# A change to a kernel

A Trainium2 kernel in Tile for eight cores. Each change is traced through the code before it is run; then its result is given, and at the end why.

## The inputs

From the reference program:

~~~python
kernel_name = 'mk_rec_standalone_d1_rec_9885f0'
~~~

The reference program's inputs, by name, type and shape, before any split over the cores:

~~~text
r_inputs: bfloat16 [4096, 201, 64]
L0_rec_att_bn_gamma: bfloat16 [192]
L0_rec_att_bn_beta: bfloat16 [192]
L0_rec_att_bn_mean: bfloat16 [192]
L0_rec_att_bn_var: bfloat16 [192]
L0_rec_att_W1: bfloat16 [192, 128]
L0_rec_att_b1: bfloat16 [128]
L0_rec_att_W2: bfloat16 [128, 64]
L0_rec_att_b2: bfloat16 [64]
L0_rec_att_W3: bfloat16 [64, 1]
L0_rec_att_b3: bfloat16 [1]
L0_rec_din_bn_gamma: bfloat16 [128]
L0_rec_din_bn_beta: bfloat16 [128]
L0_rec_din_bn_mean: bfloat16 [128]
L0_rec_din_bn_var: bfloat16 [128]
L0_rec_din_W1: bfloat16 [128, 200]
L0_rec_din_b1: bfloat16 [200]
L0_rec_din_W2: bfloat16 [200, 80]
L0_rec_din_b2: bfloat16 [80]
L0_rec_f_W: bfloat16 [80, 1]
L0_rec_f_b: bfloat16 [1]
~~~

## The kernel

This version passes the check below.

~~~python
from contextlib import ExitStack
import concourse.tile as tile
from concourse import bass, mybir
from concourse import dve_ops
BF = mybir.dt.bfloat16
F32 = mybir.dt.float32
ALU = mybir.AluOpType
ACTF = mybir.ActivationFunctionType
ENG = mybir.EngineType
NB = 512
BLK = 32
NBLK = NB // BLK
SL = 50
IB = 25
NI = NBLK * IB
CH = 4
NCH = NI // CH
G = 2
EPS = 0.001
SLOPE = 0.0003
XTB = 7
BIG = 3.4028234663852886e38
def input_shard_spec():
    return {"r_inputs": (("core_a", "core_b", "hbm"), None, None)}
def col(v):
    return v.rearrange("(p o) -> p o", o=1)
def kernel(tc, ins, outs):
    nc = tc.nc
    x = ins["r_inputs"]
    P = {k[len("L0_rec_"):]: v for k, v in ins.items() if k != "r_inputs"}
    out = outs[0]
    with ExitStack() as es:
        es.enter_context(nc.allow_non_contiguous_dma(reason="small parameter vectors"))
        es.enter_context(nc.allow_low_precision(reason="bf16 activations"))
        cst = es.enter_context(tc.sbuf_pool(name="cst", bufs=1))
        xnp = es.enter_context(tc.sbuf_pool(name="xn", bufs=10))
        xtp = es.enter_context(tc.sbuf_pool(name="xt", bufs=XTB))
        h1p = es.enter_context(tc.sbuf_pool(name="h1", bufs=3))
        h2p = es.enter_context(tc.sbuf_pool(name="h2", bufs=9))
        aip = es.enter_context(tc.sbuf_pool(name="ai", bufs=2))
        map_ = es.enter_context(tc.sbuf_pool(name="ma", bufs=3))
        psp = es.enter_context(tc.psum_pool(name="psp", bufs=1))
        pa = [psp.tile([128, 512], F32, name=f"pa{r}") for r in range(2)]
        pb = psp.tile([128, 2, 512], F32, name="pb")
        p2 = [psp.tile([128, 512], F32, name=f"p2{q}") for q in range(2)]
        zw = psp.tile([128, 512], F32, name="zw")
        px = psp.tile([128, 512], F32, name="px")
        es.enter_context(tc.manual_schedule(engines={ENG.PE, ENG.Activation, ENG.DVE, ENG.Pool}))
        xn, xt = [None] * NBLK, [None] * NBLK
        def xsrc(k):
            return x[k * BLK:(k + 1) * BLK, 0:200, :].rearrange("b (j s) d -> b j (s d)", j=4)
        def load(k):
            xn[k] = xnp.tile([128, SL * 64], BF, name="xn")
            nc.sync.dma_start(out=xn[k][:], in_=xsrc(k))
        def flip(k):
            xt[k] = xtp.tile([128, IB, 128], BF, name="xt")
            nc.sync.dma_start_transpose(out=xt[k][:], in_=xn[k][:])
        def row(v):
            return v.rearrange("(o p) -> o p", o=1)
        def twice(v):
            return v.unsqueeze(0).to_broadcast([2] + list(v.shape))
        cuts = [0, 8, 16, IB]
        pieces = list(zip(cuts, cuts[1:]))
        xn0 = [cst.tile([128, b - a, 128], BF, name=f"xn0{a}") for a, b in pieces]
        xt0 = [cst.tile([128, b - a, 128], BF, name=f"xt0{a}") for a, b in pieces]
        def load0(q):
            a, b = pieces[q]
            nc.sync.dma_start(out=xn0[q][:].rearrange("p i q -> p (i q)"), in_=xsrc(0)[:, :, a * 128:b * 128])
        vgv = cst.tile([2, 192], BF, name="vgv")
        vbm = cst.tile([2, 192], BF, name="vbm")
        w1 = cst.tile([128, 3, 128], BF, name="w1")
        news = cst.tile([128, 4, 64], BF, name="news")
        b1 = cst.tile([65, 128], BF, name="b1")
        nc.scalar.dma_start(out=vgv[1:2, :], in_=row(P["att_bn_var"]))
        nc.gpsimd.dma_start(out=vgv[0:1, :], in_=row(P["att_bn_gamma"]))
        load0(0)
        for r in range(2):
            (nc.scalar if r else nc.sync).dma_start(out=w1[r * 64:(r + 1) * 64],
                                                    in_=P["att_W1"].rearrange("(c p) h -> p c h", p=64))
        nc.gpsimd.dma_start(out=vbm[0:1, :], in_=row(P["att_bn_beta"]))
        nc.gpsimd.dma_start(out=vbm[1:2, :], in_=row(P["att_bn_mean"]))
        load0(1)
        nc.sync.dma_start(out=news[:], in_=x[:, 200, :].rearrange("(n p) d -> p n d", p=128))
        load0(2)
        nc.scalar.preload_act_table_set("sigmoid_and_others")
        for k in range(1, XTB):
            load(k)
            if k > 1:
                flip(k - 1)
        ident = cst.tile([128, 128], BF, name="ident")
        nc.vector.memset(ident[:], 1.0)
        nc.gpsimd.affine_select(out=ident[:], in_=ident[:], compare_op=ALU.is_equal, fill=0.0, base=0,
                                pattern=[[-1, 128]], channel_multiplier=1)
        nc.gpsimd.dma_start(out=b1[64:65, :], in_=row(P["att_b1"]))
        half = cst.tile([128, 3], F32, name="half")
        nc.vector.memset(half[:], -0.5)
        mask = cst.tile([128, BLK], BF, name="mask")
        nc.vector.memset(mask[:], 1.0)
        newst = cst.tile([65, NB + BLK], BF, name="newst")
        nc.vector.memset(newst[0:64, NB:NB + BLK], 0.0)
        nc.vector.memset(newst[64:65, :], 1.0)
        def flip0(q, parts):
            o = 0
            for bank, n, copy in parts:
                pt = bank[:].bitcast(BF).rearrange("p (i q) -> p i q", q=128)
                for i in range(n):
                    nc.tensor.transpose(pt[:, i, :], xn0[q][:, o + i, :], ident[:])
                copy(out=xt0[q][:, o:o + n, :], in_=pt[:, 0:n, :])
                o += n
        pv = zw[:, 0:64].bitcast(BF)
        av = [cst.tile([128, 3, 2], F32, name=f"av{q}") for q in range(2)]
        def columns(v, q):
            for c in range(3):
                for r in range(2):
                    nc.tensor.transpose(pv[r * 64:(r + 1) * 64, 6 * q + 2 * c:6 * q + 2 * c + 2],
                                        v[:, c * 64:(c + 1) * 64], ident[0:2, 0:2])
            nc.vector.tensor_copy(out=av[q][:], in_=pv[:, 6 * q:6 * q + 6].rearrange("p (c q) -> p c q", q=2))
        columns(vgv, 0)
        ve = cst.tile([128, 3], F32, name="ve")
        nc.vector.tensor_scalar(out=ve[:], in0=av[0][:, :, 1], scalar1=EPS, scalar2=None, op0=ALU.add)
        rs_ = [cst.tile([128, 2], F32, name="rs0"), cst.tile([128, 1], F32, name="rs1")]
        nc.gpsimd.tensor_tensor(out=rs_[0][:], in0=ve[:, 0:2], in1=half[:, 0:2], op=ALU.pow)
        nc.gpsimd.tensor_tensor(out=rs_[1][:], in0=ve[:, 2:3], in1=half[:, 2:3], op=ALU.pow)
        flip0(0, [(px, 8, nc.scalar.copy)])
        wg = cst.tile([128, 2, 128], F32, name="wg")
        for c in (1, 0):
            nc.vector.tensor_scalar(out=wg[:, c, :], in0=w1[:, c, :], scalar1=av[0][:, c, 0:1], scalar2=None,
                                    op0=ALU.mult)
        columns(vbm, 1)
        tb = cst.tile([128, 128], F32, name="tb")
        nc.vector.tensor_scalar(out=tb[:], in0=wg[:, 1, :], scalar1=rs_[0][:, 1:2], scalar2=None, op0=ALU.mult)
        aw = cst.tile([128, 128], BF, name="aw")
        nc.vector.scalar_tensor_tensor(out=aw[:], in0=wg[:, 0, :], scalar=rs_[0][:, 0:1], in1=tb[:],
                                       op0=ALU.mult, op1=ALU.subtract)
        sc = cst.tile([64, 3], F32, name="sc")
        nc.vector.tensor_mul(out=sc[:, 0:2], in0=rs_[0][0:64, :], in1=av[0][0:64, 0:2, 0])
        nc.vector.tensor_mul(out=sc[:, 2:3], in0=rs_[1][0:64, :], in1=av[0][0:64, 2:3, 0])
        bw = cst.tile([65, 128], BF, name="bw")
        sh = cst.tile([64, 3], F32, name="sh")
        shb = cst.tile([64, 3], BF, name="shb")
        nc.vector.tensor_mul(out=sh[:], in0=sc[:], in1=av[1][0:64, :, 1])
        nc.vector.tensor_sub(out=shb[:], in0=av[1][0:64, :, 0], in1=sh[:])
        nc.vector.scalar_tensor_tensor(out=bw[0:64, :], in0=w1[0:64, 2, :], scalar=sc[:, 2:3], in1=tb[0:64, :],
                                       op0=ALU.mult, op1=ALU.add)
        i32 = cst.tile([128, 32], BF, name="i32")
        nc.gpsimd.tensor_add(out=i32[:], in0=ident[:, 0:32], in1=ident[:, 64:96])
        ind = cst.tile([128, CH, 32, 4], BF, name="ind")
        for i in range(CH):
            nc.gpsimd.tensor_copy(out=ind[:, i, :, :], in_=i32[:].unsqueeze(2).to_broadcast([128, 32, 4]))
        flip0(1, [(p2[1], 8, nc.vector.tensor_copy)])
        pn = p2[0][0:64, 0:256].bitcast(BF)
        for n in range(4):
            nc.tensor.transpose(pn[:, n * 128:(n + 1) * 128], news[:, n, :], ident[:])
        nc.scalar.copy(out=newst[0:64, 0:NB], in_=pn)
        w2 = cst.tile([128, 64], BF, name="w2")
        b2 = cst.tile([128, 1], BF, name="b2")
        w3 = cst.tile([128, 2], BF, name="w3")
        b3 = cst.tile([128, 1], BF, name="b3")
        nc.gpsimd.dma_start(out=w2[:], in_=P["att_W2"][:, :])
        for r in range(2):
            nc.gpsimd.dma_start(out=b2[r * 64:(r + 1) * 64, :], in_=col(P["att_b2"]))
        nc.gpsimd.memset(w3[:], 0.0)
        for r in range(2):
            nc.gpsimd.dma_start(out=w3[r * 64:(r + 1) * 64, r:r + 1], in_=P["att_W3"][:, :])
        nc.gpsimd.dma_start(out=b3[:], in_=P["att_b3"].rearrange("(o q) -> o q", o=1).to_broadcast([128, 1]))
        nc.gpsimd.affine_select(out=mask[:], in_=mask[:], compare_op=ALU.is_ge, fill=0.0, base=0,
                                pattern=[[-4, BLK]], channel_multiplier=1)
        nc.gpsimd.affine_select(out=mask[:], in_=mask[:], compare_op=ALU.is_ge, fill=0.0, base=3,
                                pattern=[[4, BLK]], channel_multiplier=-1)
        b2f = cst.tile([128, 1], F32, name="b2f")
        nc.gpsimd.tensor_copy(out=b2f[:], in_=b2[:])
        b3f = cst.tile([128, 1], F32, name="b3f")
        nc.gpsimd.tensor_copy(out=b3f[:], in_=b3[:])
        CCG = ((0, 1), (1, 4), (4, 10), (10, 16))
        ccx = [cst.tile([128, b - a, BLK * 4], F32, name=f"ccx{a}") for a, b in CCG]
        ce = [cst.tile([128, 4, 128], BF, name=f"ce{q}") for q in range(4)]
        pc = zw
        def cc_of(k):
            q = [q for q, (a, b) in enumerate(CCG) if a <= k < b][0]
            return ccx[q][:, k - CCG[q][0], :]
        def batch_part():
            for c in range(3):
                nc.tensor.matmul(p2[0][64:65, 256:384], shb[:, c:c + 1], w1[0:64, c, :], start=c == 0, stop=c == 2)
            nc.vector.tensor_add(out=bw[64:65, :], in0=p2[0][64:65, 256:384], in1=b1[64:65, :])
            nc.tensor.matmul(pc[:], bw[:], newst[:, 0:NB], start=True, stop=True)
            spread(0, nc.vector.tensor_copy)
        def spread(q, copy):
            a, b = CCG[q]
            copy(out=ccx[q][:].rearrange("h k (b j) -> h (k b) j", j=4),
                 in_=pc[:, a * BLK:b * BLK].unsqueeze(2).to_broadcast([128, (b - a) * BLK, 4]))
        def by_rows(q, copy):
            for k in range(4 * q, 4 * q + 4):
                for r in range(2):
                    nc.tensor.matmul(px[r * 64:(r + 1) * 64, (k - 4 * q) * 128:(k - 4 * q + 1) * 128],
                                     newst[:, k * BLK:k * BLK + 64], bw[:], start=True, stop=True)
            copy(out=ce[q][:].rearrange("p k h -> p (k h)"), in_=px[:])
        dv = cst.tile([64, 4, 2], BF, name="dv")
        d1 = cst.tile([64, 2, 200], BF, name="d1")
        db1 = cst.tile([65, 200], BF, name="db1")
        d2 = [cst.tile([101, 2, 80], BF, name=f"d2{q}") for q in range(2)]
        fw = [cst.tile([80, 1], BF, name=f"fw{q}") for q in range(2)]
        fb = cst.tile([1, 1], BF, name="fb")
        dvv = cst.tile([64, 2], F32, name="dvv")
        dsc = cst.tile([64, 2], F32, name="dsc")
        dsh = cst.tile([64, 2], F32, name="dsh")
        dshb = cst.tile([64, 2], BF, name="dshb")
        du = cst.tile([128, 200], BF, name="du")
        dn = cst.tile([65, 200], BF, name="dn")
        fbf = cst.tile([1, 1], F32, name="fbf")
        a1 = [cst.tile([101, 2, NB], BF, name=f"a1{q}") for q in range(2)]
        a2 = [cst.tile([80, NB], BF, name=f"a2{q}") for q in range(2)]
        y = cst.tile([1, NB], BF, name="y")
        def head_load():
            for q, n in enumerate(("gamma", "beta", "mean", "var")):
                nc.gpsimd.dma_start(out=dv[:, q, :], in_=P["din_bn_" + n].rearrange("(c p) -> p c", p=64))
            nc.gpsimd.dma_start(out=d1[:], in_=P["din_W1"].rearrange("(c p) h -> p c h", p=64))
            nc.gpsimd.dma_start(out=db1[64:65, :], in_=row(P["din_b1"]))
            nc.gpsimd.dma_start(out=d2[0][0:100], in_=P["din_W2"].rearrange("(c p) h -> p c h", p=100))
            nc.gpsimd.dma_start(out=d2[0][100:101, 0, :], in_=row(P["din_b2"]))
            nc.gpsimd.dma_start(out=fw[0][:], in_=P["f_W"][:, :])
            nc.gpsimd.dma_start(out=fb[:], in_=col(P["f_b"]))
        def head_fold():
            g = nc.gpsimd
            g.tensor_scalar(out=dvv[:], in0=dv[:, 3, :], scalar1=EPS, scalar2=1.0, op0=ALU.add, op1=ALU.mult)
            g.tensor_tensor(out=dsc[:], in0=dvv[:], in1=half[0:64, 0:2], op=ALU.pow)
            g.tensor_mul(out=dsc[:], in0=dsc[:], in1=dv[:, 0, :])
            g.tensor_mul(out=dsh[:], in0=dsc[:], in1=dv[:, 2, :])
            g.tensor_sub(out=dshb[:], in0=dv[:, 1, :], in1=dsh[:])
            g.tensor_scalar(out=du[0:64, :], in0=d1[:, 0, :], scalar1=dsc[:, 0:1], scalar2=1.0,
                            op0=ALU.mult, op1=ALU.mult)
            g.tensor_scalar(out=dn[0:64, :], in0=d1[:, 1, :], scalar1=dsc[:, 1:2], scalar2=1.0,
                            op0=ALU.mult, op1=ALU.mult)
            g.dma_start(out=du[64:128, :], in_=du[0:64, :])
            g.tensor_scalar(out=d2[1][0:100], in0=d2[0][0:100], scalar1=-1.0, scalar2=1.0, op0=ALU.mult, op1=ALU.mult)
            g.tensor_scalar(out=fw[1][:], in0=fw[0][:], scalar1=-1.0, scalar2=1.0, op0=ALU.mult, op1=ALU.mult)
            g.memset(a1[0][:, 0, :], 1.0)
            g.tensor_copy(out=fbf[:], in_=fb[:])
        def head_bias():
            for c in range(2):
                nc.tensor.matmul(px[64:65, 0:200], dshb[:, c:c + 1], d1[:, c, :], start=c == 0, stop=c == 1)
            nc.vector.tensor_add(out=dn[64:65, :], in0=px[64:65, 0:200], in1=db1[64:65, :])
        def leaky(o0, o1, z, dve):
            if dve:
                nc.vector.tensor_scalar(out=o0, in0=z, scalar1=0.0, scalar2=None, op0=ALU.max)
                nc.vector.tensor_scalar(out=o1, in0=z, scalar1=-SLOPE, scalar2=0.0, op0=ALU.mult, op1=ALU.max)
            else:
                nc.scalar.activation(out=o0, in_=z, func=ACTF.Relu)
                nc.scalar.activation(out=o1, in_=z, func=ACTF.Relu, scale=-SLOPE)
        def head(lo, hi, banks, dve=(False, False, False)):
            s, n = slice(lo, hi), hi - lo
            for m in range(2):
                ms = slice(m * 100, (m + 1) * 100)
                pd = banks[m][0:100, 0:n]
                nc.tensor.matmul(pd, dn[:, ms], newst[:, s], start=True, stop=False)
                nc.tensor.matmul(pd, du[:, ms], ust[:, s], start=False, stop=True)
                leaky(a1[0][0:100, m, s], a1[1][0:100, m, s], pd, dve[m])
                yield
            pd = banks[2][0:80, 0:n]
            nc.tensor.matmul(pd, d2[0][0:101, 0, :], a1[0][0:101, 0, s], start=True, stop=False)
            nc.tensor.matmul(pd, d2[1][0:100, 0, :], a1[1][0:100, 0, s], start=False, stop=False)
            nc.tensor.matmul(pd, d2[0][0:100, 1, :], a1[0][0:100, 1, s], start=False, stop=False)
            nc.tensor.matmul(pd, d2[1][0:100, 1, :], a1[1][0:100, 1, s], start=False, stop=True)
            leaky(a2[0][:, s], a2[1][:, s], pd, dve[2])
            yield
            pd = banks[3][0:1, 0:n]
            for q in range(2):
                nc.tensor.matmul(pd, fw[q][:], a2[q][:, s], start=q == 0, stop=q == 1)
            nc.scalar.activation(out=y[:, s], in_=pd, func=ACTF.Sigmoid, bias=fbf[:, 0:1])
        ust = cst.tile([128, NB], BF, name="ust")
        h1s, h2s, mas, ais = {}, {}, {}, {}
        def xt_ap(k, rs, i, n):
            if k:
                return xt[k][rs, i:i + n, :]
            q = [q for q, (a, b) in enumerate(pieces) if a <= i < b][0]
            return xt0[q][rs, i - cuts[q]:i - cuts[q] + n, :]
        def xn_ap(k, i, r):
            o = i * 128 + r * 64
            if k:
                return xn[k][:, o:o + 64]
            q = [q for q, (a, b) in enumerate(pieces) if a <= i < b][0]
            return xn0[q][:, i - cuts[q], r * 64:(r + 1) * 64]
        def segs(c):
            i = c * CH
            while i < (c + 1) * CH:
                k = i // IB
                e = min((c + 1) * CH, (k + 1) * IB)
                yield k, i - k * IB, e - i, i - c * CH
                i = e
        def row_tile(bank, c, r, open_=False):
            rs = slice(r * 64, (r + 1) * 64)
            for k, i0, n, o in segs(c):
                nc.tensor.matmul(bank[:, o * 128:(o + n) * 128], aw[rs, :], xt_ap(k, rs, i0, n),
                                 start=o == 0, stop=not open_, skip_group_check=True)
        def batch_tile(c):
            for k, i0, n, o in segs(c):
                nc.tensor.matmul(pa[1][:, o * 128:(o + n) * 128], ce[k // 4][64:128, k % 4, :], ind[64:128, 0:n, :, :],
                                 start=False, stop=True, skip_group_check=True)
        def addrelu(o_ap, i_ap, c):
            for k, i0, n, o in segs(c):
                sl = slice(o * 128, (o + n) * 128)
                nc.vector.custom_op(
                    dve_ops.TENSOR_ADD_SAT,
                    out=o_ap[:, sl].rearrange("p (i q) -> p i q", q=128),
                    in0=i_ap[:, sl].rearrange("p (i q) -> p i q", q=128),
                    in1=cc_of(k).unsqueeze(1).to_broadcast([128, n, 128]), s0=BIG, s1=0.0)
        def l1(n, between=None):
            a, b = n * G, n * G + 1
            row_tile(pa[1], a, 1, True)
            row_tile(pa[0], a, 0)
            if between is None:
                batch_tile(a)
            row_tile(pb[:, 0, :], b, 0)
            row_tile(pb[:, 1, :], b, 1)
            if between is not None:
                between()
                batch_tile(a)
            ha = [h1p.tile([128, 512], BF, name=f"ha{r}") for r in range(2)]
            hb = h1p.tile([128, 2, 512], BF, name="hb")
            h1s[a] = [h[:] for h in ha]
            h1s[b] = [hb[:, r, :] for r in range(2)]
            nc.scalar.activation(out=ha[1][:], in_=pa[1][:], func=ACTF.Relu)
            addrelu(ha[0][:], pa[0][:], a)
            ss = list(segs(b))
            if len(ss) == 1:
                nc.vector.custom_op(
                    dve_ops.TENSOR_ADD_SAT,
                    out=hb[:].rearrange("p r (i q) -> p (r i) q", q=128),
                    in0=pb[:].rearrange("p r (i q) -> p (r i) q", q=128),
                    in1=cc_of(ss[0][0]).unsqueeze(1).to_broadcast([128, 2 * CH, 128]), s0=BIG, s1=0.0)
            else:
                for r in range(2):
                    addrelu(hb[:, r, :], pb[:, r, :], b)
        def l2(c):
            for r in range(2):
                nc.tensor.matmul(p2[c % 2][r * 64:(r + 1) * 64, :], w2[:], h1s[c][r], start=True, stop=True)
            h2s[c] = h2p.tile([128, CH * 128], BF, name="h2")
            nc.scalar.activation(out=h2s[c][:], in_=p2[c % 2][:], func=ACTF.Relu, bias=b2f[:, 0:1])
        def gate(k, lo, hi, v):
            if lo == 0:
                ais[k] = aip.tile([128, SL], F32, name="ai")
                mas[k] = {}
            m = map_.tile([128, 2 * (hi - lo), BLK], BF, name="ma" if hi - lo == IB else f"ma{lo}")
            a = ais[k][:, 2 * lo:2 * hi]
            nc.scalar.activation(out=a, in_=zw[:, k % 2 * 64 + 2 * lo:k % 2 * 64 + 2 * hi], func=ACTF.Sigmoid, bias=b3f[:, 0:1])
            v.tensor_tensor(out=m[:], in0=mask[:].unsqueeze(1).to_broadcast([128, 2 * (hi - lo), BLK]),
                            in1=a.unsqueeze(2).to_broadcast([128, 2 * (hi - lo), BLK]), op=ALU.mult)
            for i in range(lo, hi):
                mas[k][i] = m[:, 2 * (i - lo):2 * (i - lo) + 2, :]
        def l3(gi):
            k, i = divmod(gi, IB)
            c, o = divmod(gi, CH)
            for r in range(2):
                zo = k % 2 * 64 + 2 * i
                nc.tensor.matmul(zw[r * 64:(r + 1) * 64, zo:zo + 2],
                                 h2s[c][:, o * 128 + r * 64:o * 128 + (r + 1) * 64], w3[:],
                                 start=gi == 0, stop=True, skip_group_check=True)
        def wsum(k, i):
            for r in range(2):
                nc.tensor.matmul(zw[r * 64:(r + 1) * 64, 128:128 + BLK], xn_ap(k, i, r), mas[k][i][:, r, :],
                                 start=i == 0, stop=i == IB - 1, skip_group_check=True)
            if i == IB - 1:
                nc.vector.tensor_copy(out=ust[:, k * BLK:(k + 1) * BLK], in_=zw[:, 128:128 + BLK])
        zp = wp = 0
        ready = {}
        flipped = XTB - 1
        last = (NBLK - 1) * IB
        def gates(lim, most=10):
            nonlocal zp
            for _ in range(most):
                if zp >= min(lim * CH, NI) or (zp % IB == 0 and zp >= 2 * IB and wp <= (zp // IB - 2) * IB):
                    return
                l3(zp)
                zp += 1
                if zp % IB == 0 and zp < NI:
                    gate(zp // IB - 1, 0, IB, nc.gpsimd)
                    ready[zp // IB - 1] = rnd
                    return
        def sums(most):
            nonlocal wp
            for _ in range(most):
                if wp >= last or ready.get(wp // IB, rnd) + 1 >= rnd:
                    return
                wsum(*divmod(wp, IB))
                wp += 1
                if wp % IB == 0:
                    return
        NR = NCH // G
        heads = []
        for rnd in range(NR):
            g = rnd * G
            while flipped < min(NBLK, (g * CH) // IB + XTB):
                if flipped + 1 < NBLK:
                    load(flipped + 1)
                flip(flipped)
                flipped += 1
            if rnd == 0:
                def between():
                    batch_part()
                    by_rows(0, nc.scalar.copy)
                    flip0(2, [(p2[1], 8, nc.scalar.copy), (p2[0], 1, nc.scalar.copy)])
                l1(0, between)
                spread(1, nc.scalar.copy)
                continue
            l1(rnd)
            if rnd in (1, 2):
                spread(rnd + 1, nc.scalar.copy)
            if rnd in (3, 4, 5):
                by_rows(rnd - 2, nc.scalar.copy)
            if rnd == 6:
                head_load()
            if rnd == 12:
                head_fold()
            if rnd == 16:
                head_bias()
            if wp >= 8 * IB and not heads:
                heads.append(head(0, 8 * BLK, [px] * 4))
            if wp >= 13 * IB and len(heads) == 1:
                heads.append(head(8 * BLK, 13 * BLK, [px] * 4))
            if heads and rnd % 2 == 0:
                next(heads[-1], None)
            lim = g - 2 * G
            if zp < NI and zp // IB < min(zp + 10, lim * CH) // IB:
                sums(min(13, IB - 1 - wp % IB))
                gates(lim)
            else:
                gates(lim)
                sums(13)
            for c in range(g - G, g):
                l2(c)
        rnd = NR
        for h in heads:
            for _ in h:
                pass
        gates(NCH - 2 * G, 25)
        for c in range(NCH - G, NCH):
            l2(c)
        gates(NCH - G, 25)
        assert last < zp < NI
        cut = zp - last
        gate(NBLK - 1, 0, cut, nc.vector)
        rnd += 3
        while wp < last:
            sums(25)
        gates(NCH, 25)
        assert zp == NI
        gate(NBLK - 1, cut, IB, nc.vector)
        for i in range(IB):
            wsum(NBLK - 1, i)
        done = 13 * BLK
        for _ in head(done, NB, [pa[0], pa[1], pb[:, 0, :], pb[:, 1, :]], (True, False, True)):
            pass
        every = cst.tile([1, 8, NB], BF, name="every")
        with tc.collective(replica_groups=[list(range(8))], shared_outs=[every[:]], sems=1) as co:
            (recv,) = co.sems
            inc = co.remote_dma_broadcast_einops(every[:], y[:], remote_sem=recv, repeat="R p f -> S p R f")
            co.wait_inc(recv, inc, acquire=[every[:]])
        nc.sync.dma_start(out=out[:, :].rearrange("(p f) o -> p (f o)", p=1), in_=every[:].rearrange("p r f -> p (r f)"))
~~~

## The check

Each version is built for the chip and then run in the instruction-level simulator with its race detector on. The run must end, and the outputs must be finite and agree with the reference within bounds. A version can fail by a data race, a semaphore race, a deadlock, NaN or inf, wrong values, a read of memory that it has not written, or a refusal by the build. The simulator fills memory that was never written with NaN and refuses most reads of bytes that still belong to an earlier tile. Tile gives a tile its slot at its first write; tiles of one tag take their slots in the order in which the code first writes them, while other ready work may be reordered; a deadlock over slots is found when the kernel is built.

## Change 1, to the kernel above

~~~diff
--- before.py
+++ after.py
@@ -36,7 +36,7 @@
         xnp = es.enter_context(tc.sbuf_pool(name="xn", bufs=10))
         xtp = es.enter_context(tc.sbuf_pool(name="xt", bufs=XTB))
         h1p = es.enter_context(tc.sbuf_pool(name="h1", bufs=3))
-        h2p = es.enter_context(tc.sbuf_pool(name="h2", bufs=9))
+        h2p = es.enter_context(tc.sbuf_pool(name="h2", bufs=11))
         aip = es.enter_context(tc.sbuf_pool(name="ai", bufs=2))
         map_ = es.enter_context(tc.sbuf_pool(name="ma", bufs=3))
         psp = es.enter_context(tc.psum_pool(name="psp", bufs=1))
@@ -79,8 +79,8 @@
                                                     in_=P["att_W1"].rearrange("(c p) h -> p c h", p=64))
         nc.gpsimd.dma_start(out=vbm[0:1, :], in_=row(P["att_bn_beta"]))
         nc.gpsimd.dma_start(out=vbm[1:2, :], in_=row(P["att_bn_mean"]))
+        nc.sync.dma_start(out=news[:], in_=x[:, 200, :].rearrange("(n p) d -> p n d", p=128))
         load0(1)
-        nc.sync.dma_start(out=news[:], in_=x[:, 200, :].rearrange("(n p) d -> p n d", p=128))
         load0(2)
         nc.scalar.preload_act_table_set("sigmoid_and_others")
         for k in range(1, XTB):
@@ -127,6 +127,10 @@
             nc.vector.tensor_scalar(out=wg[:, c, :], in0=w1[:, c, :], scalar1=av[0][:, c, 0:1], scalar2=None,
                                     op0=ALU.mult)
         columns(vbm, 1)
+        pn = p2[0][0:64, 0:256].bitcast(BF)
+        for n in range(4):
+            nc.tensor.transpose(pn[:, n * 128:(n + 1) * 128], news[:, n, :], ident[:])
+        nc.scalar.copy(out=newst[0:64, 0:NB], in_=pn)
         tb = cst.tile([128, 128], F32, name="tb")
         nc.vector.tensor_scalar(out=tb[:], in0=wg[:, 1, :], scalar1=rs_[0][:, 1:2], scalar2=None, op0=ALU.mult)
         aw = cst.tile([128, 128], BF, name="aw")
@@ -147,21 +151,15 @@
         ind = cst.tile([128, CH, 32, 4], BF, name="ind")
         for i in range(CH):
             nc.gpsimd.tensor_copy(out=ind[:, i, :, :], in_=i32[:].unsqueeze(2).to_broadcast([128, 32, 4]))
-        flip0(1, [(p2[1], 8, nc.vector.tensor_copy)])
-        pn = p2[0][0:64, 0:256].bitcast(BF)
-        for n in range(4):
-            nc.tensor.transpose(pn[:, n * 128:(n + 1) * 128], news[:, n, :], ident[:])
-        nc.scalar.copy(out=newst[0:64, 0:NB], in_=pn)
         w2 = cst.tile([128, 64], BF, name="w2")
         b2 = cst.tile([128, 1], BF, name="b2")
-        w3 = cst.tile([128, 2], BF, name="w3")
+        w3 = cst.tile([128, 1], BF, name="w3")
         b3 = cst.tile([128, 1], BF, name="b3")
         nc.gpsimd.dma_start(out=w2[:], in_=P["att_W2"][:, :])
         for r in range(2):
             nc.gpsimd.dma_start(out=b2[r * 64:(r + 1) * 64, :], in_=col(P["att_b2"]))
-        nc.gpsimd.memset(w3[:], 0.0)
         for r in range(2):
-            nc.gpsimd.dma_start(out=w3[r * 64:(r + 1) * 64, r:r + 1], in_=P["att_W3"][:, :])
+            nc.gpsimd.dma_start(out=w3[r * 64:(r + 1) * 64, :], in_=P["att_W3"][:, :])
         nc.gpsimd.dma_start(out=b3[:], in_=P["att_b3"].rearrange("(o q) -> o q", o=1).to_broadcast([128, 1]))
         nc.gpsimd.affine_select(out=mask[:], in_=mask[:], compare_op=ALU.is_ge, fill=0.0, base=0,
                                 pattern=[[-4, BLK]], channel_multiplier=1)
@@ -178,10 +176,11 @@
         def cc_of(k):
             q = [q for q, (a, b) in enumerate(CCG) if a <= k < b][0]
             return ccx[q][:, k - CCG[q][0], :]
-        def batch_part():
+        def batch_part(second):
             for c in range(3):
                 nc.tensor.matmul(p2[0][64:65, 256:384], shb[:, c:c + 1], w1[0:64, c, :], start=c == 0, stop=c == 2)
             nc.vector.tensor_add(out=bw[64:65, :], in0=p2[0][64:65, 256:384], in1=b1[64:65, :])
+            second()
             nc.tensor.matmul(pc[:], bw[:], newst[:, 0:NB], start=True, stop=True)
             spread(0, nc.vector.tensor_copy)
         def spread(q, copy):
@@ -237,8 +236,8 @@
             g.tensor_copy(out=fbf[:], in_=fb[:])
         def head_bias():
             for c in range(2):
-                nc.tensor.matmul(px[64:65, 0:200], dshb[:, c:c + 1], d1[:, c, :], start=c == 0, stop=c == 1)
-            nc.vector.tensor_add(out=dn[64:65, :], in0=px[64:65, 0:200], in1=db1[64:65, :])
+                nc.tensor.matmul(px[64:65, 64:264], dshb[:, c:c + 1], d1[:, c, :], start=c == 0, stop=c == 1)
+            nc.vector.tensor_add(out=dn[64:65, :], in0=px[64:65, 64:264], in1=db1[64:65, :])
         def leaky(o0, o1, z, dve):
             if dve:
                 nc.vector.tensor_scalar(out=o0, in0=z, scalar1=0.0, scalar2=None, op0=ALU.max)
@@ -291,9 +290,10 @@
             for k, i0, n, o in segs(c):
                 nc.tensor.matmul(bank[:, o * 128:(o + n) * 128], aw[rs, :], xt_ap(k, rs, i0, n),
                                  start=o == 0, stop=not open_, skip_group_check=True)
-        def batch_tile(c):
+        def batch_tile(c, r):
+            rs = slice(r * 64, (r + 1) * 64)
             for k, i0, n, o in segs(c):
-                nc.tensor.matmul(pa[1][:, o * 128:(o + n) * 128], ce[k // 4][64:128, k % 4, :], ind[64:128, 0:n, :, :],
+                nc.tensor.matmul(pa[r][:, o * 128:(o + n) * 128], ce[k // 4][rs, k % 4, :], ind[rs, 0:n, :, :],
                                  start=False, stop=True, skip_group_check=True)
         def addrelu(o_ap, i_ap, c):
             for k, i0, n, o in segs(c):
@@ -303,23 +303,26 @@
                     out=o_ap[:, sl].rearrange("p (i q) -> p i q", q=128),
                     in0=i_ap[:, sl].rearrange("p (i q) -> p i q", q=128),
                     in1=cc_of(k).unsqueeze(1).to_broadcast([128, n, 128]), s0=BIG, s1=0.0)
-        def l1(n, between=None):
+        def l1(n, lim, between=None):
             a, b = n * G, n * G + 1
-            row_tile(pa[1], a, 1, True)
-            row_tile(pa[0], a, 0)
-            if between is None:
-                batch_tile(a)
-            row_tile(pb[:, 0, :], b, 0)
-            row_tile(pb[:, 1, :], b, 1)
-            if between is not None:
-                between()
-                batch_tile(a)
+            e = 1 - n % 2
+            row_tile(pa[e], a, e, True)
+            row_tile(pa[1 - e], a, 1 - e)
             ha = [h1p.tile([128, 512], BF, name=f"ha{r}") for r in range(2)]
             hb = h1p.tile([128, 2, 512], BF, name="hb")
             h1s[a] = [h[:] for h in ha]
             h1s[b] = [hb[:, r, :] for r in range(2)]
-            nc.scalar.activation(out=ha[1][:], in_=pa[1][:], func=ACTF.Relu)
-            addrelu(ha[0][:], pa[0][:], a)
+            if between is None:
+                batch_tile(a, e)
+                gates(1 - e, lim, 16)
+                row_tile(pb[:, 1 - e, :], b, 1 - e)
+                row_tile(pb[:, e, :], b, e)
+            else:
+                between(lambda: [row_tile(pb[:, r, :], b, r) for r in range(2)])
+                batch_tile(a, e)
+            gates(e, lim, 4 if lim * CH - zp[e] < 14 else 10)
+            nc.scalar.activation(out=ha[e][:], in_=pa[e][:], func=ACTF.Relu)
+            addrelu(ha[1 - e][:], pa[1 - e][:], a)
             ss = list(segs(b))
             if len(ss) == 1:
                 nc.vector.custom_op(
@@ -337,44 +340,54 @@
             nc.scalar.activation(out=h2s[c][:], in_=p2[c % 2][:], func=ACTF.Relu, bias=b2f[:, 0:1])
         def gate(k, lo, hi, v):
             if lo == 0:
-                ais[k] = aip.tile([128, SL], F32, name="ai")
+                ais[k] = aip.tile([128, IB, 2], F32, name="ai")
                 mas[k] = {}
-            m = map_.tile([128, 2 * (hi - lo), BLK], BF, name="ma" if hi - lo == IB else f"ma{lo}")
-            a = ais[k][:, 2 * lo:2 * hi]
-            nc.scalar.activation(out=a, in_=zw[:, k % 2 * 64 + 2 * lo:k % 2 * 64 + 2 * hi], func=ACTF.Sigmoid, bias=b3f[:, 0:1])
-            v.tensor_tensor(out=m[:], in0=mask[:].unsqueeze(1).to_broadcast([128, 2 * (hi - lo), BLK]),
-                            in1=a.unsqueeze(2).to_broadcast([128, 2 * (hi - lo), BLK]), op=ALU.mult)
+            n = hi - lo
+            m = map_.tile([128, n, 2, BLK], BF, name="ma" if n == IB else f"ma{lo}")
+            for r in range(2):
+                o = k % 2 * 32
+                nc.scalar.activation(out=ais[k][:, lo:hi, r], in_=(zw, px)[r][:, o + lo:o + hi], func=ACTF.Sigmoid,
+                                     bias=b3f[:, 0:1])
+            v.tensor_tensor(out=m[:].rearrange("p i r b -> p (i r) b"),
+                            in0=mask[:].unsqueeze(1).to_broadcast([128, 2 * n, BLK]),
+                            in1=ais[k][:, lo:hi, :].rearrange("p i r -> p (i r)").unsqueeze(2)
+                            .to_broadcast([128, 2 * n, BLK]), op=ALU.mult)
             for i in range(lo, hi):
-                mas[k][i] = m[:, 2 * (i - lo):2 * (i - lo) + 2, :]
-        def l3(gi):
+                mas[k][i] = m[:, i - lo, :, :]
+        def l3(gi, r):
             k, i = divmod(gi, IB)
             c, o = divmod(gi, CH)
-            for r in range(2):
-                zo = k % 2 * 64 + 2 * i
-                nc.tensor.matmul(zw[r * 64:(r + 1) * 64, zo:zo + 2],
-                                 h2s[c][:, o * 128 + r * 64:o * 128 + (r + 1) * 64], w3[:],
-                                 start=gi == 0, stop=True, skip_group_check=True)
+            rs = slice(r * 64, (r + 1) * 64)
+            zo = k % 2 * 32 + i
+            nc.tensor.matmul((zw, px)[r][:, zo:zo + 1], h2s[c][rs, o * 128:(o + 1) * 128], w3[rs, :],
+                             start=gi == 0 or r == 1, stop=True, skip_group_check=True)
         def wsum(k, i):
             for r in range(2):
-                nc.tensor.matmul(zw[r * 64:(r + 1) * 64, 128:128 + BLK], xn_ap(k, i, r), mas[k][i][:, r, :],
+                nc.tensor.matmul(zw[r * 64:(r + 1) * 64, 64:64 + BLK], xn_ap(k, i, r), mas[k][i][:, r, :],
                                  start=i == 0, stop=i == IB - 1, skip_group_check=True)
             if i == IB - 1:
-                nc.vector.tensor_copy(out=ust[:, k * BLK:(k + 1) * BLK], in_=zw[:, 128:128 + BLK])
-        zp = wp = 0
+                nc.vector.tensor_copy(out=ust[:, k * BLK:(k + 1) * BLK], in_=zw[:, 64:64 + BLK])
+        zp = [0, 0]
+        wp = 0
         ready = {}
         flipped = XTB - 1
         last = (NBLK - 1) * IB
-        def gates(lim, most=10):
-            nonlocal zp
+        NR = NCH // G
+        def gates(r, lim, most):
             for _ in range(most):
-                if zp >= min(lim * CH, NI) or (zp % IB == 0 and zp >= 2 * IB and wp <= (zp // IB - 2) * IB):
+                z = zp[r]
+                if rnd in ready.values() and rnd < NR:
                     return
-                l3(zp)
-                zp += 1
-                if zp % IB == 0 and zp < NI:
-                    gate(zp // IB - 1, 0, IB, nc.gpsimd)
-                    ready[zp // IB - 1] = rnd
+                if z >= min(lim * CH, NI) or (z % IB == 0 and z >= 2 * IB and wp <= (z // IB - 2) * IB):
                     return
+                l3(z, r)
+                zp[r] += 1
+                if zp[r] % IB == 0 and zp[r] < NI:
+                    if zp[1 - r] >= zp[r]:
+                        k = zp[r] // IB - 1
+                        gate(k, 0, IB, nc.gpsimd)
+                        ready[k] = rnd
+                        return
         def sums(most):
             nonlocal wp
             for _ in range(most):
@@ -384,7 +397,7 @@
                 wp += 1
                 if wp % IB == 0:
                     return
-        NR = NCH // G
+        HEADS = (0, 7 * BLK, 12 * BLK)
         heads = []
         for rnd in range(NR):
             g = rnd * G
@@ -394,60 +407,60 @@
                 flip(flipped)
                 flipped += 1
             if rnd == 0:
-                def between():
-                    batch_part()
+                def between(second):
+                    batch_part(second)
                     by_rows(0, nc.scalar.copy)
-                    flip0(2, [(p2[1], 8, nc.scalar.copy), (p2[0], 1, nc.scalar.copy)])
-                l1(0, between)
+                    flip0(1, [(p2[1], 8, nc.scalar.copy)])
+                l1(0, 0, between)
+                flip0(2, [(p2[1], 8, nc.scalar.copy), (p2[0], 1, nc.scalar.copy)])
                 spread(1, nc.scalar.copy)
+                by_rows(1, nc.scalar.copy)
                 continue
-            l1(rnd)
+            l1(rnd, g - 2 * G)
             if rnd in (1, 2):
                 spread(rnd + 1, nc.scalar.copy)
-            if rnd in (3, 4, 5):
-                by_rows(rnd - 2, nc.scalar.copy)
+                by_rows(rnd + 1, nc.scalar.copy)
             if rnd == 6:
                 head_load()
             if rnd == 12:
                 head_fold()
             if rnd == 16:
                 head_bias()
-            if wp >= 8 * IB and not heads:
-                heads.append(head(0, 8 * BLK, [px] * 4))
-            if wp >= 13 * IB and len(heads) == 1:
-                heads.append(head(8 * BLK, 13 * BLK, [px] * 4))
-            if heads and rnd % 2 == 0:
+            if len(heads) < 2 and wp * BLK >= HEADS[len(heads) + 1] * IB:
+                heads.append(head(HEADS[len(heads)], HEADS[len(heads) + 1], [px[:, 64:]] * 4))
+            elif heads:
                 next(heads[-1], None)
-            lim = g - 2 * G
-            if zp < NI and zp // IB < min(zp + 10, lim * CH) // IB:
-                sums(min(13, IB - 1 - wp % IB))
-                gates(lim)
-            else:
-                gates(lim)
-                sums(13)
             for c in range(g - G, g):
                 l2(c)
+            sums(10)
+        for h in heads:
+            assert next(h, None) is None
         rnd = NR
-        for h in heads:
-            for _ in h:
-                pass
-        gates(NCH - 2 * G, 25)
+        for r in range(2):
+            gates(r, NCH - 2 * G, 25)
+        for _ in range(4):
+            if min(zp) < (NCH - 2 * G) * CH:
+                rnd += 1
+                sums(25)
+                for r in range(2):
+                    gates(r, NCH - 2 * G, 25)
+        assert min(zp) == (NCH - 2 * G) * CH
+        cut = (NCH - 2 * G) * CH - last
+        gate(NBLK - 1, 0, cut, nc.vector)
         for c in range(NCH - G, NCH):
             l2(c)
-        gates(NCH - G, 25)
-        assert last < zp < NI
-        cut = zp - last
-        gate(NBLK - 1, 0, cut, nc.vector)
         rnd += 3
-        while wp < last:
-            sums(25)
-        gates(NCH, 25)
-        assert zp == NI
-        gate(NBLK - 1, cut, IB, nc.vector)
+        for c in range(NCH - 2 * G, NCH, G):
+            for r in range(2):
+                gates(r, c + G, 25)
+            gate(NBLK - 1, cut, cut + G * CH, nc.vector)
+            for _ in range(2):
+                sums(25)
+            assert wp == last
+            cut += G * CH
         for i in range(IB):
             wsum(NBLK - 1, i)
-        done = 13 * BLK
-        for _ in head(done, NB, [pa[0], pa[1], pb[:, 0, :], pb[:, 1, :]], (True, False, True)):
+        for _ in head(HEADS[-1], NB, [pa[0], pa[1], pb[:, 0, :], pb[:, 1, :]], (True, False, True)):
             pass
         every = cst.tile([1, 8, NB], BF, name="every")
         with tc.collective(replica_groups=[list(range(8))], shared_outs=[every[:]], sems=1) as co:
~~~

### Trace

1. Hunks in order.
- `h2p` goes from 9 to 11 slots.
- The `news` load moves ahead of `load0(1)` on the sync queue.
- The `pn` transposes (p2[0]) and the `newst` copy move up behind `columns(vbm, 1)`. The early `flip0(1)` goes.
- `w3` shrinks to [128, 1] and loses its memset.
- `batch_part` takes `second`.
- `head_bias` moves to px columns 64:264.
- `batch_tile` gains `r`, and `l1` alternates `e` and calls `gates`.
- `gate`/`l3` put r=0 logits in zw and r=1 logits in px, at columns 0..24 and 32..56. `wsum` moves to zw 64:96.
- `zp` becomes a pair, with new round scheduling, `HEADS` and tail.

2. Space. `h2p` grows by 2 x 1024 B. Counted roughly, xn 64000, xt 44800, h1 12288, h2 11264, ai about 450, ma 19200 and cst about 52500 give about 204500 B, against about 212992 usable. The tail tags ma0, ma9 and ma17 hold 9+8+8 = 25 steps, 3200 B per set. It fits.

3. Startup. `newst`, `news` and `ident` are created and written above the moved transposes. Piece 0 covers i 0..7 (round 0), piece 1 covers 8..15 (round 1) and piece 2 covers 16..24 (round 2). `flip0(1)` runs inside `between` and `flip0(2)` right after `l1(0)`, so each precedes its reader. `newst` is copied before `by_rows(0)` and `pc` use it. `second()` writes only pb. Closed.

4. `w3`. Both 64-row halves are written in full by the two DMAs, so nothing is left unwritten. The old l3 gave [q, s] = sum over features of h2[64s+f, q]·w3[f]. The new one contracts rows `rs` alone into column `zo` of bank r, giving the same value with s=r. `ais[k][:, lo:hi, r]` and `"p i r -> p (i r)"` restore the old order. Closed.

5. `batch_tile(c, r)` with r=0 reads `ce[..][0:64]` and `ind[0:64]`. `by_rows` fills both halves with the same product, and `i32` adds `ident[:, 0:32]` and `ident[:, 64:96]`, so rows 0..31 and 64..95 are one-hot. In each round pa[e] takes the batch term through PE and pa[1-e] takes it through `addrelu`. Each gets it once.

6. Does a later `by_rows` overwrite logits in px? It runs for q = 0 and 1 in round 0, q = 2 in round 1 and q = 3 in round 2. The first l3 needs lim > 0, so round 3. `spread(3)` reads zw in round 2, also before l3. Closed.

7. Written bits in zw. `start=gi == 0 or r == 1` leaves r=0 with one start. The Trainium skill (PSUM) says a first matmul clears bits over its bank on the quadrants written, and other matmuls add where bits are set. gi=0 has M=128, so it clears all quadrants after `pc`. Block k reuses block k-2's columns. The test `wp <= (z // IB - 2) * IB` holds it until `wsum(k-2, 0)` has been issued, and that start (r=0 and r=1) clears all four quadrants. r=0 l3 never starts again, so an open wsum sum keeps its bits. Closed.

8. Written bits in px. Each r=1 l3 starts and clears the whole bank's bits. A head step issues its whole group before yielding, and PE issues in order, so no px group is open then. Data in columns 64 and up stays. The largest head is 224 columns, ending at 288.

9. `zp` by hand.
- Round 3 (e=0): zp = [4, 8].
- Round 4: [16, 12]. Round 5: [20, 24].
- Round 6: zp[0] reaches 32, then zp[1] reaches 25 and gates block 0.
- Round 9: zp[1] = 56 and zp[0] = 50, gate 1. wp is 10 after round 8, so column reuse is allowed.
- Round 12: [80, 75], gate 2. Round 15: [100, 104], gate 3.

`rnd in ready.values()` only delays one channel, and the 16-step quota catches up. Live h2 tiles stay below 11.

10. Heads. The `assert next(h, None) is None` also holds on a yield, so completion has to be counted. Head 0 opens at wp=175, near round 30, and gets many steps. Block 11 is gated at round 40 and summed in rounds 42 to 44, so head 1 opens at 45 and gets steps in 46, 47, 48 and 49. Four steps end it, and the final `next` is one spare.

11. Tail. In round 49 zp[1] stops at 375 because wp=325, and zp[0] = 372; then `sums(10)` gives wp=335. With rnd=50, zp[0] reaches 375 and gates block 14. `rnd < NR` is false, so zp[1] runs to 384. The extra loop sums to 350 and brings zp[0] to 384. cut=9. The last two gates cover 9..17 and 17..25. `sums(25)` reaches 375, so `assert wp == last` holds. Closed.

12. Slots. gate k needs the `ma` slot of k-3, whose sums precede it in the code because wp > 25(k-2) when block k starts. `xn[k]` waits for wsum of k-10: load 11 is issued at round 13, when block 1's sums end, and xt[10] is not needed until round 31. No cycle.

13. Row tiles. The Trainium skill (PSUM) says TensorE writes from different row tiles of one tiling mode into one bank and quadrant collide. zw gets only row tile 0, from l3 and from all else; px gets row tile 64 from l3. `batch_tile` follows `row_tile` with the same `rs`. Head matmuls have K of 65 to 128. The exception is `head_bias`, with K=64 on rows 0..63 into px[64:65]. In round 16, `gates(1, 28, 4)` takes zp[1] from 104 to 108 as the last PE work of `l1`, so four row-64 matmuls into px stand directly before it.

14. Step 13 weighed. The byte ranges are disjoint (columns up to 56 against 64:264). l3 is 64x128, while `head_bias` has M=1 at column tile 64, so the two are not plainly of one tiling mode, and the skill's measurement covers one mode. Whether two modes overlap in the array is not said. This stays open as a possible bank conflict, not a certain one.

15. Weighing. Values, bits, slots and the schedule's assertions close. The riskiest new access is the r=1 logit in px beside head data, closed for values by `px[:, 64:]` and by whole groups per step. The remaining doubt is the single adjacency in round 16. The forecast is a pass, with a bank conflict as the main alternative.

Verdict before the run: it passes the check (chance of passing: 62 in 100).

### Result

The version passed the check.

## Why change 1 passed

A near version deadlocked:

~~~text
concourse.bass_interp.DeadlockException: Deadlock detected!
Tile h2_1140 (needed by I-1141, InstActivation from kernel.py::340) is waiting for a slot of tag 'h2' (without tag= or offset=, a tile's tag is its name) of pool 'h2' (bufs=9); all of that tag's slots are held by h2_1032, h2_1036, h2_1079, h2_1083, h2_1136, h2_937, h2_941, h2_989, h2_993.
Tile xn_1153 (needed by I-1154, InstDMACopy from kernel.py::54) is waiting for a slot of tag 'xn' (without tag= or offset=, a tile's tag is its name) of pool 'xn' (bufs=10); all of that tag's slots are held by xn_155, xn_159, xn_163, xn_167, xn_286, xn_422, xn_557, xn_709, xn_860, xn_995.
[cut]
~~~

From that version to this one (the hunks that bear on the fault; 5 others are left out):

~~~diff
--- before.py
+++ after.py
@@ -37,5 +37,5 @@
         xtp = es.enter_context(tc.sbuf_pool(name="xt", bufs=XTB))
         h1p = es.enter_context(tc.sbuf_pool(name="h1", bufs=3))
-        h2p = es.enter_context(tc.sbuf_pool(name="h2", bufs=9))
+        h2p = es.enter_context(tc.sbuf_pool(name="h2", bufs=11))
         aip = es.enter_context(tc.sbuf_pool(name="ai", bufs=2))
         map_ = es.enter_context(tc.sbuf_pool(name="ma", bufs=3))
@@ -315,5 +315,5 @@
             if between is None:
                 batch_tile(a, e)
-                gates(1 - e, lim, 12)
+                gates(1 - e, lim, 16)
                 row_tile(pb[:, 1 - e, :], b, 1 - e)
                 row_tile(pb[:, e, :], b, e)
@@ -321,5 +321,5 @@
                 between(lambda: [row_tile(pb[:, r, :], b, r) for r in range(2)])
                 batch_tile(a, e)
-            gates(e, lim, 5)
+            gates(e, lim, 4 if lim * CH - zp[e] < 14 else 10)
             nc.scalar.activation(out=ha[e][:], in_=pa[e][:], func=ACTF.Relu)
             addrelu(ha[1 - e][:], pa[1 - e][:], a)
@@ -385,5 +388,5 @@
                         gate(k, 0, IB, nc.gpsimd)
                         ready[k] = rnd
-                    return
+                        return
         def sums(most):
             nonlocal wp
~~~

The h2 slots were the easiest to break. Tile c frees its slot only after both channels' l3 steps 4c to 4c+3, so the slower entry of `zp` sets the demand. The round quotas `gates(1 - e, lim, 16)` and `gates(e, lim, 4 if lim * CH - zp[e] < 14 else 10)`, and the `return` now under `if zp[1 - r] >= zp[r]:`, hold that lag down. By hand, at most 7 tiles are live at a round's end. `bufs=11` is slack over that, and 9 would probably do (not run).

The near version had quotas 12 and 5, and returned at every multiple of 25. By hand, the slower entry of its `zp` ends round 18 at 100, and round 19 brings it to 105. That frees tiles 0 to 25, while round 18 has asked for 36: ten against nine. This fits the message, where `h2_1140` is the second tile of its round and nine older ones hold the slots. Tile 26 is freed by l3 steps of round 20. Those stand on PE behind `row_tile(pa[1 - e], a, 1 - e)`, which in round 20 rewrites pa[0] and so needs round 19's Relu; that Relu stands on Activation behind I-1141. The waiting xn tile is likely a consequence. The deciding rule, a slot held until its last reader, comes from the code and the message.

The trace in hindsight. The forecast was right. Step 9 decided it: it ran the two counters and concluded "Live h2 tiles stay below 11", which a recount confirms (at most 7), though it did not draw out the PE and Activation cycle that a larger lag closes. Step 11 is false in "zp[0] = 372": round 48 ends with `zp` = [366, 360], and round 49 adds 4, giving 370. The tail still reaches 375 and then 384, and its assertions hold. The open doubt of steps 13 and 14, l3 beside `head_bias` in px, raised nothing in the simulator; for the chip it stays open. No verdict rested on left-out lines.

To carry over. When a change splits a consumer into two channels with per-round quotas, run the slower counter through the boundary rounds and compare unreleased tiles with `bufs`, counting only releases that the engines can reach while the allocating instruction waits.
